# Two MetaFormer blocks with deformable convolution, routed experts and token-choosing experts

A Trainium2 kernel in Tile, and a series of changes to it. Each change is traced through the code, then its result is given.

For each of four images, `phase_a` runs 17 times; it normalises 16 bands of rows, writes four shifted copies of the pixels into a DRAM `table`, computes the offsets by matmul, and lets `positions` fill `index` and `weight`. `sampled` then gathers nine taps per row from GpSimd, weights them on VectorE and accumulates the convolution in `pc`, while the generator `mixed` of the previous group advances one step per row through routing, expert mixing, reflected mixing and gate logits. `phase_a` of the next image is interleaved on every second group, so two images are live in the double-buffered pools. The later stages read `log_d` and `x2_d` back, choose eight tokens per expert, run the expert network and write to `out` the sum of its result and the rows of `x2_d`. Tile places the semaphores and slots from the accesses to each tile, including the tiles in DRAM.

## The inputs

The reference program's inputs, by name, type and shape:

~~~text
x: float32 [4, 128, 128, 128]
L0_conv_w_off: float32 [18, 128, 3, 3]
L0_conv_w_conv: float32 [128, 128, 3, 3]
L0_ffn_router_w: float32 [128, 8]
L0_ffn_router_b: float32 [8]
L0_ffn_expert_w: float32 [8, 128, 128]
L0_ffn_expert_b: float32 [8, 128]
L1_conv_alphas: float32 [128, 128]
L1_conv_betas: float32 [128, 128]
L1_ffn_gate_w: float32 [64, 128]
L1_ffn_gate_b: float32 [64]
L1_ffn_weight1: float32 [64, 129, 512]
L1_ffn_weight2: float32 [64, 513, 128]
~~~

## The kernel

This version passes the check below.

~~~python
from contextlib import ExitStack
import concourse.bass as bass
import concourse.tile as tile
from concourse import mybir
from concourse.masks import make_identity
from concourse._compat import with_exitstack
F32 = mybir.dt.float32
I32 = mybir.dt.int32
U32 = mybir.dt.uint32
AF = mybir.ActivationFunctionType
ALU = mybir.AluOpType
AX = mybir.AxisListType
PSUM = bass.MemoryType.PSUM
DRAM = bass.MemoryType.DRAM
P = 128
NB = 4
NTOK = P * P
E0 = 8
E1 = 64
HID = 512
NJ = HID // P
TOPK = 8
TAPS = 9
EPS_C = 1e-6
EPS_T = 1e-5
RB = 8
CB = 32
PAD = P + 1
NENT = PAD + NTOK
LOWEST = -3.0e38
def row_groups():
    groups = []
    for g in range(31):
        y, z = 1 + 2 * g, 126 - 2 * g
        groups.append(([y, y + 1, z, z + 1], [3, 2, 1, 0], [(0, y, 2), (2, z, 2)]))
    groups.append(([63, 64, 65, 0], [2, 1, 0, 3], [(0, 63, 3), (3, 0, 1)]))
    return groups
@with_exitstack
def metaformer_kernel(
    ctx: ExitStack,
    tc: tile.TileContext,
    x: bass.AP,
    w_off: bass.AP,
    w_conv: bass.AP,
    router_w: bass.AP,
    router_b: bass.AP,
    expert_w: bass.AP,
    expert_b: bass.AP,
    alphas: bass.AP,
    gate_w: bass.AP,
    gate_b: bass.AP,
    weight1: bass.AP,
    weight2: bass.AP,
    out: bass.AP,
):
    nc = tc.nc
    out_cm = out.rearrange("b c h w -> b c (h w)")
    const = ctx.enter_context(tc.tile_pool(name="const", bufs=1))
    dram = ctx.enter_context(tc.tile_pool(name="dram", bufs=1, space=DRAM))
    ident = const.tile([P, P], F32, name="ident")
    make_identity(nc, ident)
    eps_c = const.tile([P, 1], F32, name="eps_c")
    nc.vector.memset(eps_c, EPS_C)
    eps_t = const.tile([P, 1], F32, name="eps_t")
    nc.vector.memset(eps_t, EPS_T)
    x2_d = dram.tile([NB * NTOK, P], F32, name="x2_d")
    log_d = [dram.tile([2 * E1, NTOK], F32, name=f"log_d{p}") for p in range(NB // 2)]
    def rstd_of(pool, mv, n, eps, tag):
        r = pool.tile([P, n], F32, name=f"{tag}_rs", tag=f"{tag}_rs")
        nc.scalar.activation(r, mv[:, :, 1], AF.Sqrt, bias=eps)
        nc.vector.reciprocal(r, r)
        return r
    def layernorm(pool, src, dst, n, eps, tag):
        st = pool.tile([P, n, 6], F32, name=f"{tag}_st", tag=f"{tag}_st")
        mv = pool.tile([P, n, 2], F32, name=f"{tag}_mv", tag=f"{tag}_mv")
        for i in range(n):
            nc.vector.bn_stats(st[:, i, :], src(i))
            nc.vector.bn_aggr(mv[:, i, :], st[:, i, :])
        r = rstd_of(pool, mv, n, eps, tag)
        for i in range(n):
            nc.vector.tensor_scalar(
                dst[:, i, :], src(i), mv[:, i, 0:1], r[:, i : i + 1], ALU.subtract, ALU.mult
            )
    with ExitStack() as main:
        wts = main.enter_context(tc.tile_pool(name="wts", bufs=1))
        pa = main.enter_context(tc.tile_pool(name="pa", bufs=2))
        pt = main.enter_context(tc.tile_pool(name="pt", bufs=1))
        pw = main.enter_context(tc.tile_pool(name="pw", bufs=2))
        pg = main.enter_context(tc.tile_pool(name="pg", bufs=3))
        pb = main.enter_context(tc.tile_pool(name="pb", bufs=2))
        p_tr = main.enter_context(tc.tile_pool(name="p_tr", bufs=2, space=PSUM))
        p_off = main.enter_context(tc.tile_pool(name="p_off", bufs=1, space=PSUM))
        p_cv = main.enter_context(tc.tile_pool(name="p_cv", bufs=1, space=PSUM))
        p_ex = main.enter_context(tc.tile_pool(name="p_ex", bufs=1, space=PSUM))
        p_m = main.enter_context(tc.tile_pool(name="p_m", bufs=2, space=PSUM))
        tabs = main.enter_context(tc.tile_pool(name="tabs", bufs=2, space=DRAM))
        woff_sb = wts.tile([P, TAPS, 2 * TAPS], F32, name="woff_sb")
        nc.sync.dma_start(out=woff_sb, in_=w_off)
        wconv_sb = wts.tile([P, TAPS, P], F32, name="wconv_sb")
        nc.sync.dma_start(out=wconv_sb, in_=w_conv)
        rw_sb = wts.tile([P, E0], F32, name="rw_sb")
        nc.sync.dma_start(out=rw_sb, in_=router_w)
        rb_bc = wts.tile([P, E0], F32, name="rb_bc")
        nc.sync.dma_start(out=rb_bc, in_=router_b.unsqueeze(0).to_broadcast([P, E0]))
        ew_sb = wts.tile([P, E0, P], F32, name="ew_sb")
        nc.sync.dma_start(out=ew_sb, in_=expert_w.rearrange("e d c -> d e c"))
        eb_sb = wts.tile([P, E0, P], F32, name="eb_sb")
        nc.vector.memset(eb_sb, 0.0)
        nc.sync.dma_start(out=eb_sb[0:1], in_=expert_b.unsqueeze(0))
        zeros = wts.tile([P, P], F32, name="zeros")
        nc.vector.memset(zeros, 0.0)
        row0 = wts.tile([P, P], F32, name="row0")
        nc.vector.memset(row0, 0.0)
        nc.vector.memset(row0[0:1, :], 1.0)
        aT_sb = wts.tile([P, P], F32, name="aT_sb")
        nc.sync.dma_start(out=aT_sb, in_=alphas)
        gwT_sb = wts.tile([P, E1], F32, name="gwT_sb")
        nc.sync.dma_start(out=gwT_sb, in_=gate_w)
        gb_sb = wts.tile([E1, 1], F32, name="gb_sb")
        nc.sync.dma_start(out=gb_sb, in_=gate_b.unsqueeze(1))
        flip = wts.tile([P, P], F32, name="flip")
        nc.gpsimd.memset(flip, 0.0)
        for base in (0, -P):
            nc.gpsimd.affine_select(
                out=flip,
                in_=flip,
                compare_op=ALU.not_equal,
                fill=1.0,
                base=base,
                pattern=[[1, P]],
                channel_multiplier=1,
            )
        by_i = wts.tile([P, CB, 3, 3], I32, name="by_i")
        nc.gpsimd.iota(by_i, pattern=[[1, CB], [1, 3], [0, 3]], base=-1, channel_multiplier=0)
        by = wts.tile([P, CB, TAPS], F32, name="by")
        nc.vector.tensor_copy(by, by_i.rearrange("p y a b -> p y (a b)"))
        bx_i = wts.tile([P, 3, 3], I32, name="bx_i")
        nc.gpsimd.iota(bx_i, pattern=[[0, 3], [1, 3]], base=-1, channel_multiplier=1)
        bx = wts.tile([P, TAPS], F32, name="bx")
        nc.vector.tensor_copy(bx, bx_i.rearrange("p a b -> p (a b)"))
        e_i = wts.tile([P, E0], I32, name="e_i")
        nc.gpsimd.iota(e_i, pattern=[[1, E0]], base=0, channel_multiplier=0)
        e_f = wts.tile([P, E0], F32, name="e_f")
        nc.vector.tensor_copy(e_f, e_i)
        class Image:
            def __init__(self, b):
                self.b = b
                self.table = tabs.tile([NENT, 4 * P], F32, name=f"table{b}", tag="table")
                self.index = pw.tile([P, P, TAPS], I32, name=f"index{b}", tag="index")
                self.weight = pw.tile([P, P, TAPS, 4], F32, name=f"weight{b}", tag="weight")
                self.xp = None
                self.off = {}
                for s in range(4):
                    e0 = PAD - (s // 2) * P - s % 2
                    for a, z in ((0, e0), (e0 + NTOK, NENT)):
                        for r in range(a, z, P):
                            n = min(P, z - r)
                            nc.sync.dma_start(
                                out=self.table[r : r + n, s * P : (s + 1) * P], in_=zeros[:n, :]
                            )
        def offsets_of(im, y):
            q = y // CB
            if q not in im.off:
                im.off[q] = pa.tile([P, CB, 2 * TAPS], F32, name=f"off{im.b}_{q}", tag="off")
            return im.off[q][:, y % CB, :]
        def phase_a(im, t):
            last = t == P // RB
            xp = pa.tile([P, RB + 2, P + 2], F32, name=f"xp{im.b}_{t}", tag="xp")
            if t == 0:
                nc.vector.memset(xp[:, 0:2, :], 0.0)
            else:
                nc.scalar.copy(xp[:, 0:2, :], im.xp[:, RB : RB + 2, :])
            if last:
                nc.vector.memset(xp[:, 2:3, :], 0.0)
            else:
                nc.vector.memset(xp[:, 2:, 0 : P + 2 : P + 1], 0.0)
                xc = pa.tile([P, RB, P], F32, name="xc", tag="xc")
                nc.sync.dma_start(out=xc, in_=x[im.b, :, t * RB : (t + 1) * RB, :])
                xn = pa.tile([P, RB, P], F32, name="xn", tag="xn")
                for h in range(RB // 4):
                    tr = p_tr.tile([P, 4, P], F32, name="tr", tag="tr")
                    for i in range(4):
                        nc.tensor.transpose(tr[:, i, :], xc[:, 4 * h + i, :], ident)
                    layernorm(
                        pa, lambda i: tr[:, i, :], xn[:, 4 * h : 4 * h + 4, :], 4, eps_c, "a"
                    )
                for s in range(4):
                    e0 = (t * RB - s // 2) * P - s % 2 + PAD
                    nc.scalar.dma_start(
                        out=im.table[e0 : e0 + RB * P, s * P : (s + 1) * P].rearrange(
                            "(y x) c -> x y c", x=P
                        ),
                        in_=xn,
                    )
                for h in range(RB // 4):
                    tr = p_tr.tile([P, 4, P], F32, name="tr", tag="tr")
                    for i in range(4):
                        nc.tensor.transpose(tr[:, i, :], xn[:, 4 * h + i, :], ident)
                    nc.scalar.copy(xp[:, 2 + 4 * h : 6 + 4 * h, 1 : P + 1], tr)
            im.xp = xp
            first, stop = (1 if t == 0 else 0), (1 if last else RB)
            po = p_off.tile([P, RB, 2 * TAPS], F32, name="po", tag="po")
            for i in range(first, stop):
                for k in range(TAPS):
                    nc.tensor.matmul(
                        po[:, i, :],
                        lhsT=xp[:, i + k // 3, k % 3 : k % 3 + P],
                        rhs=woff_sb[:, k, :],
                        start=(k == 0),
                        stop=(k == TAPS - 1),
                    )
            y0 = t * RB - 1 + first
            y1 = t * RB - 1 + stop
            cut = min(y1, (y0 // CB + 1) * CB)
            for a, z in ((y0, cut), (cut, y1)):
                if z > a:
                    i = a - (t * RB - 1)
                    offsets_of(im, a)
                    nc.vector.tensor_copy(
                        im.off[a // CB][:, a % CB : a % CB + z - a, :], po[:, i : i + z - a, :]
                    )
                    if z % CB == 0:
                        positions(im, z // CB - 1)
        def axis_of(pos, which):
            lo = pt.tile([P, CB, TAPS], F32, name=f"lo{which}", tag=f"lo{which}")
            li = pt.tile([P, CB, TAPS], I32, name=f"li{which}", tag="li")
            w = pt.tile([P, 2, CB, TAPS], F32, name=f"w{which}", tag=f"w{which}")
            cl = pt.tile([P, CB, TAPS], F32, name=f"cl{which}", tag="cl")
            nc.vector.tensor_scalar(cl, pos, 0.0, float(P - 2), ALU.max, ALU.min)
            nc.vector.tensor_copy(li, cl)
            nc.vector.tensor_copy(lo, li)
            nc.vector.tensor_tensor(cl, lo, cl, ALU.is_gt)
            nc.vector.tensor_tensor(lo, lo, cl, ALU.subtract)
            nc.vector.tensor_tensor(w[:, 0], pos, lo, ALU.subtract)
            nc.vector.tensor_scalar(w[:, 1], w[:, 0], -1.0, None, ALU.add)
            wf = w.rearrange("p i y k -> p (i y k)")
            nc.vector.scalar_tensor_tensor(wf, wf, -1.0, wf, ALU.mult, ALU.min)
            nc.vector.tensor_scalar(wf, wf, 1.0, 0.0, ALU.add, ALU.max)
            return lo, w
        def positions(im, q):
            off = im.off.pop(q)
            dy = off.rearrange("p y (k d) -> p y k d", d=2)[:, :, :, 0]
            dx = off.rearrange("p y (k d) -> p y k d", d=2)[:, :, :, 1]
            rows = slice(q * CB, (q + 1) * CB)
            py = pt.tile([P, CB, TAPS], F32, name="py", tag="py")
            nc.vector.scalar_tensor_tensor(py, by, float(q * CB), dy, ALU.add, ALU.add)
            px = pt.tile([P, CB, TAPS], F32, name="px", tag="px")
            nc.vector.tensor_tensor(px, dx, bx.unsqueeze(1).to_broadcast([P, CB, TAPS]), ALU.add)
            ylo, wy = axis_of(py, "y")
            xlo, wx = axis_of(px, "x")
            for s in range(4):
                nc.vector.tensor_tensor(
                    im.weight[:, rows, :, s], wy[:, s // 2], wx[:, s % 2], ALU.mult
                )
            nc.vector.scalar_tensor_tensor(xlo, ylo, float(P), xlo, ALU.mult, ALU.add)
            nc.vector.tensor_scalar(xlo, xlo, float(PAD), None, ALU.add)
            nc.vector.tensor_copy(im.index[:, rows, :], xlo)
        def transposed(src, n, pool, tag, by=None):
            tr = p_tr.tile([P, n, P], F32, name="tr", tag="tr")
            for i in range(n):
                if by is None:
                    nc.tensor.transpose(tr[:, i, :], src(i), ident)
                else:
                    nc.tensor.matmul(tr[:, i, :], lhsT=src(i), rhs=by, start=True, stop=True)
            dst = pool.tile([P, n, P], F32, name=tag, tag=tag)
            nc.scalar.copy(dst, tr)
            return dst
        def sampled(im, group):
            rows, _, runs = group
            b = im.b
            x1 = pb.tile([P, 4, P], F32, name="x1", tag="x1")
            xg = pb.tile([P, 4, P], F32, name="xg", tag="xg")
            for s, y, n in runs:
                nc.sync.dma_start(out=xg[:, s : s + n, :], in_=x[b, :, y : y + n, :])
            pc = p_cv.tile([P, 4, P], F32, name="pc", tag="pc")
            for s, y in enumerate(rows):
                g = pg.tile([P, TAPS, 4, P], F32, name="g", tag="g")
                for k in range(TAPS):
                    nc.gpsimd.indirect_dma_start(
                        out=g[:, k].rearrange("p s c -> p (s c)"),
                        out_offset=None,
                        in_=im.table,
                        in_offset=bass.IndirectOffsetOnAxis(ap=im.index[:, y, k : k + 1], axis=0),
                    )
                gf = g.rearrange("p k s c -> p (k s) c")
                wf = im.weight[:, y].rearrange("p k s -> p (k s)")
                nc.vector.tensor_tensor(
                    gf, gf, wf.unsqueeze(2).to_broadcast([P, 4 * TAPS, P]), ALU.mult
                )
                nc.vector.tensor_tensor(g[:, :, 0:2], g[:, :, 0:2], g[:, :, 2:4], ALU.add)
                nc.vector.tensor_tensor(g[:, :, 0], g[:, :, 0], g[:, :, 1], ALU.add)
                nc.tensor.matmul(pc[:, s, :], lhsT=xg[:, s, :], rhs=ident, start=True, stop=False)
                for k0 in range(0, TAPS, 3):
                    sT = transposed(lambda i: g[:, k0 + i, 0, :], 3, pb, "sT")
                    for i in range(3):
                        nc.tensor.matmul(
                            pc[:, s, :],
                            lhsT=sT[:, i, :],
                            rhs=wconv_sb[:, k0 + i, :],
                            start=False,
                            stop=(k0 + i == TAPS - 1),
                        )
                if s == 3:
                    nc.scalar.copy(x1, pc)
                yield x1
        def mixed(im, group, x1):
            _, minus, runs = group
            b = im.b
            tn = pb.tile([P, 4, P], F32, name="tn", tag="tn")
            layernorm(pb, lambda i: x1[:, i, :], tn, 4, eps_t, "b")
            tnT = transposed(lambda i: tn[:, i, :], 4, pb, "tnT")
            pl = p_m.tile([P, 4, E0], F32, name="pl", tag="pm")
            for s in range(4):
                nc.tensor.matmul(pl[:, s, :], lhsT=tnT[:, s, :], rhs=rw_sb, start=True, stop=True)
            yield
            lg = pb.tile([P, 4, E0], F32, name="lg", tag="lg")
            nc.vector.tensor_tensor(lg, pl, rb_bc.unsqueeze(1).to_broadcast([P, 4, E0]), ALU.add)
            m8 = pb.tile([P, 4, E0], F32, name="m8", tag="m8")
            i8 = pb.tile([P, 4, E0], U32, name="i8", tag="i8")
            for s in range(4):
                nc.vector.max(out=m8[:, s, :], in_=lg[:, s, :])
                nc.vector.max_index(out=i8[:, s, :], in_max=m8[:, s, :], in_values=lg[:, s, :])
            share = pb.tile([P, 4, 2], F32, name="share", tag="share")
            e2 = pb.tile([P, 4], F32, name="e2", tag="e2")
            nc.vector.tensor_tensor(e2, m8[:, :, 1], m8[:, :, 0], ALU.subtract)
            nc.scalar.activation(e2, e2, AF.Exp)
            nc.vector.tensor_scalar(share[:, :, 0], e2, 1.0, None, ALU.add)
            nc.vector.reciprocal(share[:, :, 0], share[:, :, 0])
            nc.vector.tensor_tensor(share[:, :, 1], e2, share[:, :, 0], ALU.mult)
            ix = pb.tile([P, 4, 2], F32, name="ix", tag="ix")
            nc.vector.tensor_copy(ix, i8[:, :, 0:2])
            oh = pb.tile([P, 4, 2, E0], F32, name="oh", tag="oh")
            nc.vector.tensor_tensor(
                oh.rearrange("p s j e -> p (s j) e"),
                e_f.unsqueeze(1).to_broadcast([P, 8, E0]),
                ix.rearrange("p s j -> p (s j)").unsqueeze(2).to_broadcast([P, 8, E0]),
                ALU.is_equal,
            )
            nc.vector.tensor_tensor(
                oh.rearrange("p s j e -> p (s j) e"),
                oh.rearrange("p s j e -> p (s j) e"),
                share.rearrange("p s j -> p (s j)").unsqueeze(2).to_broadcast([P, 8, E0]),
                ALU.mult,
            )
            gate = pb.tile([P, 4, E0], F32, name="gate", tag="gate")
            nc.vector.tensor_tensor(gate, oh[:, :, 0, :], oh[:, :, 1, :], ALU.add)
            mix = pb.tile([P, 4, P], F32, name="mix", tag="mix")
            for s in range(4):
                pe = p_ex.tile([P, E0, P], F32, name="pe", tag="pe")
                for h in range(2):
                    e = slice(4 * h, 4 * h + 4)
                    nc.tensor.matmul(
                        pe[:, e, :], lhsT=tnT[:, s, :], rhs=ew_sb[:, e, :], start=True, stop=False
                    )
                    nc.tensor.matmul(
                        pe[:, e, :], lhsT=row0, rhs=eb_sb[:, e, :], start=False, stop=True
                    )
                prod = pb.tile([P, E0, P], F32, name="prod", tag="prod")
                nc.vector.tensor_tensor(
                    prod, pe, gate[:, s, :].unsqueeze(2).to_broadcast([P, E0, P]), ALU.mult
                )
                nc.vector.tensor_reduce(
                    mix[:, s, :], prod.rearrange("p e c -> p c e"), AX.X, ALU.add
                )
            nc.vector.tensor_tensor(x1, x1, mix, ALU.add)
            yield
            xn1 = pb.tile([P, 4, P], F32, name="xn1", tag="tn")
            layernorm(pb, lambda i: x1[:, i, :], xn1, 4, eps_c, "c")
            xfT = transposed(lambda i: xn1[:, i, :], 4, pb, "tnT", by=flip)
            ps = p_m.tile([P, 4, P], F32, name="ps", tag="pm")
            for s in range(4):
                nc.tensor.matmul(
                    ps[:, s, :], lhsT=xfT[:, minus[s], :], rhs=aT_sb, start=True, stop=True
                )
            x2 = pb.tile([P, 4, P], F32, name="x2", tag="x2")
            nc.vector.tensor_tensor(x2, ps, x1, ALU.add)
            for s, y, n in runs:
                r0 = b * NTOK + y * P
                nc.sync.dma_start(
                    out=x2_d[r0 : r0 + n * P, :].rearrange("(y x) c -> x y c", x=P),
                    in_=x2[:, s : s + n, :],
                )
            yield
            tn2 = pb.tile([P, 4, P], F32, name="tn2", tag="tn")
            layernorm(pb, lambda i: x2[:, i, :], tn2, 4, eps_t, "d")
            tn2T = transposed(lambda i: tn2[:, i, :], 4, pb, "tnT")
            pq = p_m.tile([E1, 4, P], F32, name="pq", tag="pm")
            nc.tensor.matmul(pq, lhsT=gwT_sb, rhs=tn2T, start=True, stop=True)
            lq = pb.tile([E1, 4, P], F32, name="lq", tag="lq")
            nc.scalar.activation(lq, pq, AF.Identity, bias=gb_sb)
            h = (b % 2) * E1
            for s, y, n in runs:
                nc.sync.dma_start(
                    out=log_d[b // 2][h : h + E1, y * P : (y + n) * P],
                    in_=lq[:, s : s + n, :].rearrange("p s c -> p (s c)"),
                )
        groups = row_groups()
        n_a = P // RB + 1
        cur = Image(0)
        for t in range(n_a):
            phase_a(cur, t)
        before = iter(())
        for b in range(NB):
            nxt = Image(b + 1) if b + 1 < NB else None
            t = 0
            for i, group in enumerate(groups):
                for x1 in sampled(cur, group):
                    next(before, None)
                before = mixed(cur, group, x1)
                if nxt is not None and i % 2 == 0:
                    phase_a(nxt, t)
                    t += 1
            if nxt is not None:
                for t in range(t, n_a):
                    phase_a(nxt, t)
                cur = nxt
        for _ in before:
            pass
    keep = ctx.enter_context(tc.tile_pool(name="keep", bufs=1))
    chosen = []
    inv_sum = []
    poolT = keep.tile([P, E1, NB], F32, name="poolT")
    with ExitStack() as top:
        big = top.enter_context(tc.tile_pool(name="big", bufs=1))
        sm = top.enter_context(tc.tile_pool(name="sm", bufs=1))
        p_k = top.enter_context(tc.tile_pool(name="p_k", bufs=2, space=PSUM))
        for p in range(NB // 2):
            lo = keep.tile([P, NTOK], F32, name=f"chosen{p}")
            for h in range(4):
                c = slice(h * NTOK // 4, (h + 1) * NTOK // 4)
                nc.sync.dma_start(out=lo[:, c], in_=log_d[p][:, c])
            m8 = sm.tile([P, TOPK], F32, name="km8", tag="km8")
            nc.vector.max(out=m8, in_=lo)
            i8 = sm.tile([P, TOPK], U32, name="ki8", tag="ki8")
            nc.vector.max_index(out=i8, in_max=m8, in_values=lo)
            rest = big.tile([P, NTOK], F32, name="rest", tag="rest")
            nc.vector.match_replace(
                out=rest, in_to_replace=m8, in_values=lo, imm_value=LOWEST
            )
            nc.vector.tensor_tensor(rest, rest, lo, ALU.not_equal)
            nmax = sm.tile([P, 1], F32, name="nmax", tag="nmax")
            nc.vector.tensor_scalar(nmax, m8[:, 0:1], -1.0, None, ALU.mult)
            tot = sm.tile([P, 1], F32, name="tot", tag="tot")
            nc.scalar.activation(lo, lo, AF.Exp, bias=nmax, accum_out=tot)
            nc.vector.tensor_tensor(lo, lo, rest, ALU.mult)
            inv = keep.tile([P, 1], F32, name=f"inv{p}")
            nc.vector.reciprocal(inv, tot)
            chosen.append(lo)
            inv_sum.append(inv)
            val = sm.tile([P, TOPK], F32, name="val", tag="val")
            nc.scalar.activation(val, m8, AF.Exp, bias=nmax)
            nc.vector.tensor_scalar(val, val, inv, None, ALU.mult)
            base = sm.tile([P, 1], F32, name="base", tag="base")
            for h in range(2):
                nc.vector.memset(base[h * E1 : (h + 1) * E1], float((2 * p + h) * NTOK))
            fi = sm.tile([P, TOPK], F32, name="fi", tag="fi")
            nc.vector.tensor_copy(fi, i8)
            nc.vector.tensor_scalar(fi, fi, base, None, ALU.add)
            gi = sm.tile([P, TOPK], I32, name="gi", tag="gi")
            nc.vector.tensor_copy(gi, fi)
            tok = sm.tile([P, TOPK, P], F32, name="tok", tag="tok")
            for k in range(TOPK):
                nc.gpsimd.indirect_dma_start(
                    out=tok[:, k, :],
                    out_offset=None,
                    in_=x2_d,
                    in_offset=bass.IndirectOffsetOnAxis(ap=gi[:, k : k + 1], axis=0),
                )
            layernorm(sm, lambda i: tok[:, i, :], tok, TOPK, eps_t, "k")
            nc.vector.tensor_tensor(
                tok, tok, val.unsqueeze(2).to_broadcast([P, TOPK, P]), ALU.mult
            )
            pooled = sm.tile([P, P], F32, name="pooled", tag="pooled")
            nc.vector.tensor_reduce(pooled, tok.rearrange("p k c -> p c k"), AX.X, ALU.add)
            pk = p_k.tile([P, 2, E1], F32, name="pk", tag="pk")
            nc.tensor.transpose(pk.rearrange("p b e -> p (b e)"), pooled, ident)
            nc.scalar.copy(
                poolT[:, :, 2 * p : 2 * p + 2], pk.rearrange("p b e -> p e b")
            )
    outT = keep.tile([P, NB, E1], F32, name="outT")
    with ExitStack() as ffn:
        wp = ffn.enter_context(tc.tile_pool(name="wp", bufs=2))
        fp = ffn.enter_context(tc.tile_pool(name="fp", bufs=1))
        p_h = ffn.enter_context(tc.tile_pool(name="p_h", bufs=2, space=PSUM))
        p_o = ffn.enter_context(tc.tile_pool(name="p_o", bufs=1, space=PSUM))
        p_b = ffn.enter_context(tc.tile_pool(name="p_b", bufs=2, space=PSUM))
        b1 = fp.tile([E1, HID], F32, name="b1")
        nc.scalar.dma_start(out=b1, in_=weight1[:, P, :])
        b2 = fp.tile([E1, P], F32, name="b2")
        nc.scalar.dma_start(out=b2, in_=weight2[:, HID, :])
        b1T = fp.tile([P, E1, NJ], F32, name="b1T")
        for j in range(NJ):
            pbt = p_b.tile([P, E1], F32, name="pbt", tag="pbt")
            nc.tensor.transpose(pbt, b1[:, j * P : (j + 1) * P], ident[:E1, :E1])
            nc.vector.tensor_copy(b1T[:, :, j], pbt)
        b2T = fp.tile([P, E1], F32, name="b2T")
        pbt = p_b.tile([P, E1], F32, name="pbt", tag="pbt")
        nc.tensor.transpose(pbt, b2, ident[:E1, :E1])
        nc.vector.tensor_copy(b2T, pbt)
        EC = 4
        po = p_o.tile([P, E1, NB], F32, name="po2", tag="po2")
        for c in range(E1 // EC):
            ce = slice(c * EC, (c + 1) * EC)
            w1 = wp.tile([P, EC, HID], F32, name="w1", tag="w1")
            nc.sync.dma_start(out=w1, in_=weight1[ce, 0:P, :].rearrange("e d h -> d e h"))
            w2 = wp.tile([P, EC, NJ, P], F32, name="w2", tag="w2")
            for e in range(EC):
                nc.scalar.dma_start(
                    out=w2[:, e],
                    in_=weight2[c * EC + e, 0:HID, :].rearrange("(j p) o -> p j o", p=P),
                )
            ph = p_h.tile([P, EC, NJ, NB], F32, name="ph", tag="ph")
            for e in range(EC):
                for j in range(NJ):
                    nc.tensor.matmul(
                        ph[:, e, j, :],
                        lhsT=w1[:, e, j * P : (j + 1) * P],
                        rhs=poolT[:, c * EC + e, :],
                        start=True,
                        stop=True,
                    )
            hb = wp.tile([P, EC * NJ, NB], F32, name="hb", tag="hb")
            nc.vector.tensor_tensor(
                hb,
                ph.rearrange("p e j b -> p (e j) b"),
                b1T[:, ce, :]
                .rearrange("p e j -> p (e j)")
                .unsqueeze(2)
                .to_broadcast([P, EC * NJ, NB]),
                ALU.add,
            )
            nc.scalar.activation(hb, hb, AF.Gelu)
            for e in range(EC):
                for j in range(NJ):
                    nc.tensor.matmul(
                        po[:, c * EC + e, :],
                        lhsT=w2[:, e, j, :],
                        rhs=hb[:, e * NJ + j, :],
                        start=(j == 0),
                        stop=(j == NJ - 1),
                    )
        nc.vector.tensor_tensor(
            outT.rearrange("p b e -> p e b"),
            po,
            b2T.unsqueeze(2).to_broadcast([P, E1, NB]),
            ALU.add,
        )
    with ExitStack() as fin:
        fi = fin.enter_context(tc.tile_pool(name="fin", bufs=3))
        fo = fin.enter_context(tc.tile_pool(name="fo", bufs=1))
        p_f = fin.enter_context(tc.tile_pool(name="p_f", bufs=4, space=PSUM))
        for p in range(NB // 2):
            px = p_f.tile([P, P], F32, name="px2", tag="pf")
            nc.tensor.transpose(
                px, outT[:, 2 * p : 2 * p + 2, :].rearrange("p b e -> p (b e)"), ident
            )
            for h in range(2):
                b = 2 * p + h
                mine = fo.tile([P, P], F32, name=f"mine{b}")
                nc.vector.memset(mine, 0.0)
                part = slice(h * E1, (h + 1) * E1)
                nc.vector.tensor_scalar(
                    mine[part], px[part], inv_sum[p][part], None, ALU.mult
                )
                for t in range(P // RB):
                    xt = fi.tile([P, RB, P], F32, name="xt", tag="xt")
                    r0 = b * NTOK + t * RB * P
                    nc.sync.dma_start(
                        out=xt,
                        in_=x2_d[r0 : r0 + RB * P, :].rearrange("(y x) c -> x y c", x=P),
                    )
                    ob = fi.tile([P, RB, P], F32, name="ob", tag="ob")
                    for g in range(RB // 4):
                        c0 = (t * RB + 4 * g) * P
                        pf = p_f.tile([P, 4, P], F32, name="pf", tag="pf")
                        nc.tensor.matmul(
                            pf,
                            lhsT=mine,
                            rhs=chosen[p][:, c0 : c0 + 4 * P],
                            start=True,
                            stop=False,
                        )
                        for i in range(4):
                            nc.tensor.matmul(
                                pf[:, i, :],
                                lhsT=xt[:, 4 * g + i, :],
                                rhs=ident,
                                start=False,
                                stop=(i == 3),
                            )
                        if g % 2 == 0:
                            nc.vector.tensor_copy(ob[:, 4 * g : 4 * g + 4, :], pf)
                        else:
                            nc.scalar.copy(ob[:, 4 * g : 4 * g + 4, :], pf)
                    nc.scalar.dma_start(
                        out=out_cm[b, :, t * RB * P : (t + 1) * RB * P],
                        in_=ob.rearrange("p y x -> p (y x)"),
                    )
def kernel(**inputs):
    import numpy as np
    import concourse.bacc as bacc
    from concourse.bass_utils import run_bass_kernel_spmd
    w_off = inputs["L0_conv_w_off"].transpose(1, 2, 3, 0).reshape(P, TAPS, 2 * TAPS)
    w_conv = inputs["L0_conv_w_conv"].transpose(1, 2, 3, 0).reshape(P, TAPS, P)
    given = {
        "x": inputs["x"],
        "w_off": w_off,
        "w_conv": w_conv,
        "router_w": inputs["L0_ffn_router_w"],
        "router_b": inputs["L0_ffn_router_b"],
        "expert_w": inputs["L0_ffn_expert_w"],
        "expert_b": inputs["L0_ffn_expert_b"],
        "alphas": inputs["L1_conv_alphas"].T,
        "gate_w": inputs["L1_ffn_gate_w"].T,
        "gate_b": inputs["L1_ffn_gate_b"],
        "weight1": inputs["L1_ffn_weight1"],
        "weight2": inputs["L1_ffn_weight2"],
    }
    nc = bacc.Bacc("TRN2", target_bir_lowering=False, num_devices=1)
    arrays, args = {}, []
    for name, a in given.items():
        a = np.ascontiguousarray(a)
        arrays[f"in_{name}"] = a
        args.append(
            nc.dram_tensor(
                f"in_{name}", a.shape, mybir.dt.from_np(a.dtype), kind="ExternalInput"
            ).ap()
        )
    args.append(nc.dram_tensor("out_0", (NB, P, P, P), F32, kind="ExternalOutput").ap())
    with tile.TileContext(nc) as tc:
        metaformer_kernel(tc, *args)
    r = run_bass_kernel_spmd(nc, [arrays], core_ids=[0])
    return r.results[0]["out_0"]
~~~

## The check

Each version is built for the chip and then run in the instruction-level simulator with its race detector on. The run must end, and the outputs must be finite and agree with the reference within bounds. A version can fail by a data race (a PSUM bank conflict among them), a semaphore race, a deadlock, NaN or inf, wrong values, a read of memory that it has not written, or a refusal by the build. The simulator fills memory that was never written with NaN and refuses most reads of bytes that still belong to an earlier tile. Tile gives a tile its slot at its first write; tiles of one tag take their slots in the order in which the code first writes them, while other ready work may be reordered; a deadlock over slots is found when the kernel is built.

## Change 1, to the kernel above

~~~diff
--- before.py
+++ after.py
@@ -54,6 +54,7 @@
     out: bass.AP,
 ):
     nc = tc.nc
+    x_cm = x.rearrange("b c h w -> b c h w")
     out_cm = out.rearrange("b c h w -> b c (h w)")
     const = ctx.enter_context(tc.tile_pool(name="const", bufs=1))
     dram = ctx.enter_context(tc.tile_pool(name="dram", bufs=1, space=DRAM))
@@ -86,7 +87,7 @@
         pa = main.enter_context(tc.tile_pool(name="pa", bufs=2))
         pt = main.enter_context(tc.tile_pool(name="pt", bufs=1))
         pw = main.enter_context(tc.tile_pool(name="pw", bufs=2))
-        pg = main.enter_context(tc.tile_pool(name="pg", bufs=3))
+        pg = main.enter_context(tc.tile_pool(name="pg", bufs=2))
         pb = main.enter_context(tc.tile_pool(name="pb", bufs=2))
         p_tr = main.enter_context(tc.tile_pool(name="p_tr", bufs=2, space=PSUM))
         p_off = main.enter_context(tc.tile_pool(name="p_off", bufs=1, space=PSUM))
@@ -175,7 +176,7 @@
             else:
                 nc.vector.memset(xp[:, 2:, 0 : P + 2 : P + 1], 0.0)
                 xc = pa.tile([P, RB, P], F32, name="xc", tag="xc")
-                nc.sync.dma_start(out=xc, in_=x[im.b, :, t * RB : (t + 1) * RB, :])
+                nc.sync.dma_start(out=xc, in_=x_cm[im.b, :, t * RB : (t + 1) * RB, :])
                 xn = pa.tile([P, RB, P], F32, name="xn", tag="xn")
                 for h in range(RB // 4):
                     tr = p_tr.tile([P, 4, P], F32, name="tr", tag="tr")
@@ -221,9 +222,10 @@
                     )
                     if z % CB == 0:
                         positions(im, z // CB - 1)
-        def axis_of(pos, which):
+        def axis_of(pos, q, which):
             lo = pt.tile([P, CB, TAPS], F32, name=f"lo{which}", tag=f"lo{which}")
             li = pt.tile([P, CB, TAPS], I32, name=f"li{which}", tag="li")
+            gt = pt.tile([P, CB, TAPS], F32, name=f"gt{which}", tag="gt")
             w = pt.tile([P, 2, CB, TAPS], F32, name=f"w{which}", tag=f"w{which}")
             cl = pt.tile([P, CB, TAPS], F32, name=f"cl{which}", tag="cl")
             nc.vector.tensor_scalar(cl, pos, 0.0, float(P - 2), ALU.max, ALU.min)
@@ -246,8 +248,8 @@
             nc.vector.scalar_tensor_tensor(py, by, float(q * CB), dy, ALU.add, ALU.add)
             px = pt.tile([P, CB, TAPS], F32, name="px", tag="px")
             nc.vector.tensor_tensor(px, dx, bx.unsqueeze(1).to_broadcast([P, CB, TAPS]), ALU.add)
-            ylo, wy = axis_of(py, "y")
-            xlo, wx = axis_of(px, "x")
+            ylo, wy = axis_of(py, q, "y")
+            xlo, wx = axis_of(px, q, "x")
             for s in range(4):
                 nc.vector.tensor_tensor(
                     im.weight[:, rows, :, s], wy[:, s // 2], wx[:, s % 2], ALU.mult
@@ -265,13 +267,12 @@
             dst = pool.tile([P, n, P], F32, name=tag, tag=tag)
             nc.scalar.copy(dst, tr)
             return dst
-        def sampled(im, group):
-            rows, _, runs = group
+        def phase_b(im, group):
+            rows, minus, runs = group
             b = im.b
-            x1 = pb.tile([P, 4, P], F32, name="x1", tag="x1")
             xg = pb.tile([P, 4, P], F32, name="xg", tag="xg")
             for s, y, n in runs:
-                nc.sync.dma_start(out=xg[:, s : s + n, :], in_=x[b, :, y : y + n, :])
+                nc.sync.dma_start(out=xg[:, s : s + n, :], in_=x_cm[b, :, y : y + n, :])
             pc = p_cv.tile([P, 4, P], F32, name="pc", tag="pc")
             for s, y in enumerate(rows):
                 g = pg.tile([P, TAPS, 4, P], F32, name="g", tag="g")
@@ -300,19 +301,14 @@
                             start=False,
                             stop=(k0 + i == TAPS - 1),
                         )
-                if s == 3:
-                    nc.scalar.copy(x1, pc)
-                yield x1
-        def mixed(im, group, x1):
-            _, minus, runs = group
-            b = im.b
+            x1 = pb.tile([P, 4, P], F32, name="x1", tag="x1")
+            nc.scalar.copy(x1, pc)
             tn = pb.tile([P, 4, P], F32, name="tn", tag="tn")
             layernorm(pb, lambda i: x1[:, i, :], tn, 4, eps_t, "b")
             tnT = transposed(lambda i: tn[:, i, :], 4, pb, "tnT")
             pl = p_m.tile([P, 4, E0], F32, name="pl", tag="pm")
             for s in range(4):
                 nc.tensor.matmul(pl[:, s, :], lhsT=tnT[:, s, :], rhs=rw_sb, start=True, stop=True)
-            yield
             lg = pb.tile([P, 4, E0], F32, name="lg", tag="lg")
             nc.vector.tensor_tensor(lg, pl, rb_bc.unsqueeze(1).to_broadcast([P, 4, E0]), ALU.add)
             m8 = pb.tile([P, 4, E0], F32, name="m8", tag="m8")
@@ -363,10 +359,9 @@
                     mix[:, s, :], prod.rearrange("p e c -> p c e"), AX.X, ALU.add
                 )
             nc.vector.tensor_tensor(x1, x1, mix, ALU.add)
-            yield
-            xn1 = pb.tile([P, 4, P], F32, name="xn1", tag="tn")
+            xn1 = pb.tile([P, 4, P], F32, name="xn1", tag="xn1")
             layernorm(pb, lambda i: x1[:, i, :], xn1, 4, eps_c, "c")
-            xfT = transposed(lambda i: xn1[:, i, :], 4, pb, "tnT", by=flip)
+            xfT = transposed(lambda i: xn1[:, i, :], 4, pb, "xfT", by=flip)
             ps = p_m.tile([P, 4, P], F32, name="ps", tag="pm")
             for s in range(4):
                 nc.tensor.matmul(
@@ -380,7 +375,6 @@
                     out=x2_d[r0 : r0 + n * P, :].rearrange("(y x) c -> x y c", x=P),
                     in_=x2[:, s : s + n, :],
                 )
-            yield
             tn2 = pb.tile([P, 4, P], F32, name="tn2", tag="tn")
             layernorm(pb, lambda i: x2[:, i, :], tn2, 4, eps_t, "d")
             tn2T = transposed(lambda i: tn2[:, i, :], 4, pb, "tnT")
@@ -396,26 +390,23 @@
                 )
         groups = row_groups()
         n_a = P // RB + 1
-        cur = Image(0)
+        images = {0: Image(0)}
         for t in range(n_a):
-            phase_a(cur, t)
-        before = iter(())
+            phase_a(images[0], t)
         for b in range(NB):
-            nxt = Image(b + 1) if b + 1 < NB else None
+            nxt = None
+            if b + 1 < NB:
+                nxt = images[b + 1] = Image(b + 1)
             t = 0
             for i, group in enumerate(groups):
-                for x1 in sampled(cur, group):
-                    next(before, None)
-                before = mixed(cur, group, x1)
-                if nxt is not None and i % 2 == 0:
+                phase_b(images[b], group)
+                if nxt is not None and i % 2 == 1:
                     phase_a(nxt, t)
                     t += 1
             if nxt is not None:
                 for t in range(t, n_a):
                     phase_a(nxt, t)
-                cur = nxt
-        for _ in before:
-            pass
+            del images[b]
     keep = ctx.enter_context(tc.tile_pool(name="keep", bufs=1))
     chosen = []
     inv_sum = []
~~~

The change joins sampled and mixed into one straight phase_b, cuts pg to two buffers, gives xn1 and xfT their own tags, declares gt, and moves interleaved phase_a calls to odd groups. Two things are to be checked: whether all n_a bands of phase_a are issued for an image before its first phase_b, and whether the tags first written in phase_b get free slots in code order.

`n_a = P // RB + 1` is 17, and image 0 receives `phase_a` for t = 0 to 16 before the `b` loop. During image b the test `i % 2 == 1` selects 16 of 32 groups, which gives t = 0 to 15. `for t in range(t, n_a)` then issues t = 16 before the next b. Bands 4, 8, 12 and 16 copy rows up to 32, 64, 96 and 128, so `positions` runs for all four q. Every row of `index` and `weight` is therefore written before that image's first gather.

`phase_b` contains no `yield`, so each call runs to its end. Every tile that it creates has its last reader in the same call: `pc` is read by the copy into `x1`, `g` by its own row's transposes, `pe` by `prod`, and `pl`, `ps` and `pq` by `lg`, `x2` and `lq`. When a tag needs a slot again, all readers of the older tile stand earlier in the code. Code order is thus a legal order, even for the single slots of `pc` and `pe`. `gt` is never written and takes no slot; `cl` still carries the comparison. The `g` buffer given up is 18,432 bytes per partition, more than the 8,192 that the double-buffered `xn1` and `xfT` add together with the 1,152 of a `gt`.

Verdict: it passes the check.

Result: the version passed the check.

## Change 2, to the kernel above

~~~diff
--- before.py
+++ after.py
@@ -312,7 +312,6 @@
             pl = p_m.tile([P, 4, E0], F32, name="pl", tag="pm")
             for s in range(4):
                 nc.tensor.matmul(pl[:, s, :], lhsT=tnT[:, s, :], rhs=rw_sb, start=True, stop=True)
-            yield
             lg = pb.tile([P, 4, E0], F32, name="lg", tag="lg")
             nc.vector.tensor_tensor(lg, pl, rb_bc.unsqueeze(1).to_broadcast([P, 4, E0]), ALU.add)
             m8 = pb.tile([P, 4, E0], F32, name="m8", tag="m8")
@@ -363,10 +362,9 @@
                     mix[:, s, :], prod.rearrange("p e c -> p c e"), AX.X, ALU.add
                 )
             nc.vector.tensor_tensor(x1, x1, mix, ALU.add)
-            yield
-            xn1 = pb.tile([P, 4, P], F32, name="xn1", tag="tn")
+            xn1 = pb.tile([P, 4, P], F32, name="xn1", tag="xn1")
             layernorm(pb, lambda i: x1[:, i, :], xn1, 4, eps_c, "c")
-            xfT = transposed(lambda i: xn1[:, i, :], 4, pb, "tnT", by=flip)
+            xfT = transposed(lambda i: xn1[:, i, :], 4, pb, "xfT", by=flip)
             ps = p_m.tile([P, 4, P], F32, name="ps", tag="pm")
             for s in range(4):
                 nc.tensor.matmul(
~~~

The change removes two of the three yields in mixed and gives xn1 and xfT tags of their own instead of tn and tnT. Two things are to be checked: whether the remaining steps of mixed all run before the next group's mixed replaces before, and whether the SBUF pools fit per partition with the two added double-buffered tags beside three g buffers.

`sampled` yields once per row, so `next(before, None)` is called four times per group. `mixed` keeps one `yield`, before `tn2`, and so has two steps. The first call runs through the `x2_d` stores, the second ends with the `log_d` stores, and the other two return None. The last group is drained by `for _ in before`. The first place holds.

Per partition, with each tile rounded up to 32 bytes, the SBUF pools opened before `pb` take: `const` 576, `wts` 18,368, `pa` 2 × 15,872, `pt` 11,520, `pw` 2 × 23,040 and `pg` 3 × 18,432. Together they are 163,584 bytes. The Trainium skill's page "SBUF — State Buffer" gives about 208 KiB usable, 212,992 bytes, which leaves at most 49,408.

`pb` held 21,312 bytes per buffer while `xn1` and `xfT` shared the tags `tn` and `tnT`. The two new tags add 2,048 each, giving 25,408, and with `bufs=2` the pool needs 50,816 bytes. That exceeds the remainder by at least 1,408, so `pb` cannot be placed.

Verdict: the build refuses it.

Result: the version was refused by the build.

~~~text
ValueError: Not enough space for pool "pb" with 49.625 kb per partition, max_allocated=0 in MemoryType.SB. There was 48.09375 kb per partition left
  Pool allocated at kernel.py:90
  line 629, in kernel: metaformer_kernel(tc, *args)
~~~

## Change 3, on top of change 1

~~~diff
--- before.py
+++ after.py
@@ -87,7 +87,7 @@
         pa = main.enter_context(tc.tile_pool(name="pa", bufs=2))
         pt = main.enter_context(tc.tile_pool(name="pt", bufs=1))
         pw = main.enter_context(tc.tile_pool(name="pw", bufs=2))
-        pg = main.enter_context(tc.tile_pool(name="pg", bufs=2))
+        pg = main.enter_context(tc.tile_pool(name="pg", bufs=3))
         pb = main.enter_context(tc.tile_pool(name="pb", bufs=2))
         p_tr = main.enter_context(tc.tile_pool(name="p_tr", bufs=2, space=PSUM))
         p_off = main.enter_context(tc.tile_pool(name="p_off", bufs=1, space=PSUM))
@@ -231,8 +231,8 @@
             nc.vector.tensor_scalar(cl, pos, 0.0, float(P - 2), ALU.max, ALU.min)
             nc.vector.tensor_copy(li, cl)
             nc.vector.tensor_copy(lo, li)
-            nc.vector.tensor_tensor(cl, lo, cl, ALU.is_gt)
-            nc.vector.tensor_tensor(lo, lo, cl, ALU.subtract)
+            nc.vector.tensor_tensor(gt, lo, cl, ALU.is_gt)
+            nc.vector.tensor_tensor(lo, lo, gt, ALU.subtract)
             nc.vector.tensor_tensor(w[:, 0], pos, lo, ALU.subtract)
             nc.vector.tensor_scalar(w[:, 1], w[:, 0], -1.0, None, ALU.add)
             wf = w.rearrange("p i y k -> p (i y k)")
~~~

The change raises pg from two buffers to three and writes the comparison in axis_of into gt instead of over cl. Two things are to be checked: whether all SBUF pools open together fit per partition with a third g beside the tags xn1, xfT and gt, and whether lo minus gt is the floor of cl for both axes.

The tags of `pt` now include a written `gt` of 32 × 9 floats, 1,152 bytes. Seven tiles of that size plus `wy` and `wx` at 2,304 make 12,672 bytes per partition. With 32-byte rounding the other SBUF pools opened before `pb` take `const` 576, `wts` 18,368, `pa` 31,744 and `pw` 46,080. One `g` is 9 × 4 × 128 floats, 18,432 bytes, so three take 55,296.

These sum to 164,736 bytes. The Trainium skill's page "SBUF — State Buffer" puts the usable part at about 208 KiB, 212,992 bytes, which leaves at most 48,256. `pb` has 25,408 bytes per buffer, of which `xn1` and `xfT` are 2,048 each under tags of their own. Its two buffers need 50,816. The last SBUF pool of the stage is short by at least 2,560 bytes and cannot be placed.

In `axis_of`, `gt` is 1 exactly where `lo` rounded above `cl`, so `lo` minus `gt` is the floor for both axes. That place is sound, but the kernel is refused for space.

Verdict: the build refuses it.

Result: the version was refused by the build.

~~~text
ValueError: Not enough space for pool "pb" with 49.625 kb per partition, max_allocated=0 in MemoryType.SB. There was 46.96875 kb per partition left
  Pool allocated at kernel.py:91
  line 622, in kernel: metaformer_kernel(tc, *args)
~~~

## Change 4, on top of change 1

This one passes the check and is taken as given; a later change starts from it.

~~~diff
--- before.py
+++ after.py
@@ -231,8 +231,8 @@
             nc.vector.tensor_scalar(cl, pos, 0.0, float(P - 2), ALU.max, ALU.min)
             nc.vector.tensor_copy(li, cl)
             nc.vector.tensor_copy(lo, li)
-            nc.vector.tensor_tensor(cl, lo, cl, ALU.is_gt)
-            nc.vector.tensor_tensor(lo, lo, cl, ALU.subtract)
+            nc.vector.tensor_tensor(gt, lo, cl, ALU.is_gt)
+            nc.vector.tensor_tensor(lo, lo, gt, ALU.subtract)
             nc.vector.tensor_tensor(w[:, 0], pos, lo, ALU.subtract)
             nc.vector.tensor_scalar(w[:, 1], w[:, 0], -1.0, None, ALU.add)
             wf = w.rearrange("p i y k -> p (i y k)")
~~~

## Change 5, to the kernel above

~~~diff
--- before.py
+++ after.py
@@ -312,7 +312,6 @@
             pl = p_m.tile([P, 4, E0], F32, name="pl", tag="pm")
             for s in range(4):
                 nc.tensor.matmul(pl[:, s, :], lhsT=tnT[:, s, :], rhs=rw_sb, start=True, stop=True)
-            yield
             lg = pb.tile([P, 4, E0], F32, name="lg", tag="lg")
             nc.vector.tensor_tensor(lg, pl, rb_bc.unsqueeze(1).to_broadcast([P, 4, E0]), ALU.add)
             m8 = pb.tile([P, 4, E0], F32, name="m8", tag="m8")
~~~

The change removes the first yield in mixed, so that the router matmuls and the expert mixing are issued in one step. Two things are to be checked: whether the next(before, None) calls still exhaust mixed before a new one takes its place, and whether the new issue order lets the tr, pm and pe tiles obtain their PSUM slots without a circular wait.

`sampled` reaches `yield x1` once for each of its four rows, and the main loop calls `next(before, None)` after each. `mixed` now has two yields, hence three steps: routing through the expert sum, then `xn1` through the `x2_d` stores, then `tn2` through the `log_d` stores. The third call runs to the end and the fourth returns None, so nothing is left when `before` is replaced. After the last image `for _ in before` drains the final group.

PSUM holds two banks of `tr`, one each of `po` and `pc`, two for the one `pe`, and two of `pm`. Every call of `transposed` copies its `tr` out before returning, so no `tr` stays open over a yield. Each `pe` is read by its `prod` before the next `pe` is written. The tag `pm` is written in the order `pl`, `ps`, `pq`; `pq` takes the slot of `pl`, whose reader `lg` is already issued, and the next `pl` takes that of `ps`, read by `x2`. `mixed` never touches `pc`. Each needed slot is freed by earlier lines, so no circle can close.

Verdict: it passes the check.

Result: the version passed the check.

## Change 6, on top of change 4

~~~diff
--- before.py
+++ after.py
@@ -87,7 +87,7 @@
         pa = main.enter_context(tc.tile_pool(name="pa", bufs=2))
         pt = main.enter_context(tc.tile_pool(name="pt", bufs=1))
         pw = main.enter_context(tc.tile_pool(name="pw", bufs=2))
-        pg = main.enter_context(tc.tile_pool(name="pg", bufs=2))
+        pg = main.enter_context(tc.tile_pool(name="pg", bufs=3))
         pb = main.enter_context(tc.tile_pool(name="pb", bufs=2))
         p_tr = main.enter_context(tc.tile_pool(name="p_tr", bufs=2, space=PSUM))
         p_off = main.enter_context(tc.tile_pool(name="p_off", bufs=1, space=PSUM))
@@ -176,7 +176,7 @@
             else:
                 nc.vector.memset(xp[:, 2:, 0 : P + 2 : P + 1], 0.0)
                 xc = pa.tile([P, RB, P], F32, name="xc", tag="xc")
-                nc.sync.dma_start(out=xc, in_=x_cm[im.b, :, t * RB : (t + 1) * RB, :])
+                nc.sync.dma_start(out=xc, in_=x[im.b, :, t * RB : (t + 1) * RB, :])
                 xn = pa.tile([P, RB, P], F32, name="xn", tag="xn")
                 for h in range(RB // 4):
                     tr = p_tr.tile([P, 4, P], F32, name="tr", tag="tr")
@@ -235,9 +235,8 @@
             nc.vector.tensor_tensor(lo, lo, gt, ALU.subtract)
             nc.vector.tensor_tensor(w[:, 0], pos, lo, ALU.subtract)
             nc.vector.tensor_scalar(w[:, 1], w[:, 0], -1.0, None, ALU.add)
-            wf = w.rearrange("p i y k -> p (i y k)")
-            nc.vector.scalar_tensor_tensor(wf, wf, -1.0, wf, ALU.mult, ALU.min)
-            nc.vector.tensor_scalar(wf, wf, 1.0, 0.0, ALU.add, ALU.max)
+            nc.vector.tensor_scalar(w, w, 0.0, 1.0, ALU.abs_max, ALU.min)
+            nc.vector.tensor_scalar(w, w, -1.0, 1.0, ALU.mult, ALU.add)
             return lo, w
         def positions(im, q):
             off = im.off.pop(q)
~~~

The change raises pg to three buffers, reads xc from x instead of x_cm, and computes the interpolation weights with abs_max and min. Two things are to be checked: whether the two tensor_scalar calls on w give max(0, 1 - |w|), and whether the SBUF pools fit per partition with a third g beside the tags xn1, xfT and gt.

If `abs_max` with 0.0 turns each `w` into its magnitude, `min` with 1.0 caps it at 1. The second call multiplies by -1 and adds 1, giving 1 - min(|w|, 1), which equals max(0, 1 - |w|). On paper, the arithmetic of the first place is then right. Reading `x` in place of `x_cm` changes nothing, since that rearrange keeps all axes.

Placement does not succeed. Per partition, rounded to 32 bytes, the SBUF pools before `pb` take `const` 576, `wts` 18,368, `pa` 31,744, `pt` 12,672 with `gt`, `pw` 46,080, and `pg` 3 × 18,432 = 55,296. The sum is 164,736 bytes. The Trainium skill's page "SBUF — State Buffer" gives about 208 KiB usable, 212,992 bytes, so at most 48,256 remain.

`pb` carries separate `xn1` and `xfT` tiles of 2,048 bytes and totals 25,408 per buffer, 50,816 for two. It is at least 2,560 bytes too large for what is left.

Verdict: the build refuses it.

Result: the version was refused by the build.

~~~text
ValueError: Not enough space for pool "pb" with 49.625 kb per partition, max_allocated=0 in MemoryType.SB. There was 46.96875 kb per partition left
  Pool allocated at kernel.py:91
  line 621, in kernel: metaformer_kernel(tc, *args)
~~~

## Change 7, to the kernel above

~~~diff
--- before.py
+++ after.py
@@ -86,7 +86,7 @@
         pa = main.enter_context(tc.tile_pool(name="pa", bufs=2))
         pt = main.enter_context(tc.tile_pool(name="pt", bufs=1))
         pw = main.enter_context(tc.tile_pool(name="pw", bufs=2))
-        pg = main.enter_context(tc.tile_pool(name="pg", bufs=3))
+        pg = main.enter_context(tc.tile_pool(name="pg", bufs=2))
         pb = main.enter_context(tc.tile_pool(name="pb", bufs=2))
         p_tr = main.enter_context(tc.tile_pool(name="p_tr", bufs=2, space=PSUM))
         p_off = main.enter_context(tc.tile_pool(name="p_off", bufs=1, space=PSUM))
~~~

The change lowers the pg pool from three buffers to two, so that g rotates between two slots. Two things are to be checked: whether each g's last reader, the transposes into tr, can finish without needing a later g, and whether the gathers into a reused slot are held until those transposes have read the earlier g.

Each `g` is created, gathered, weighted, summed and transposed inside one pass of `for s, y in enumerate(rows)`. Its last readers are the nine transposes that `transposed` issues over `k0` = 0, 3, 6. They need a `tr` slot, which is freed by `nc.scalar.copy(dst, tr)` into `sT`. `sT` is freed by the matmuls into `pc`, and `pc` by the copy into `x1` of the previous group. All of these belong to the same row or to earlier code. The steps of `mixed` interleaved at each `yield` use no `g`. So row r finishes without row r + 1 or r + 2, and two slots cannot close a circle.

With two slots, row r + 2 takes the slot of row r. Tile's release of a tile depends on all its accessors: the nine gathers, the three VectorE operations and the nine TensorE transposes. The first gather of row r + 2 writes the slot only after that release, and Tile emits the semaphore wait for it. The gather therefore cannot overwrite `g[:, k0 + i, 0, :]` while a transpose still reads it, and the later taps fill the same newly owned tile.

Verdict: it passes the check.

Result: the version passed the check.
